# A change to a kernel

A Trainium2 kernel in raw Bass. Each change is traced through the code before it is run; then its result is given, and at the end why.

## The inputs

From the reference program:

~~~python
kernel_name = 'mk_adj_preln_d2_adj_r2_5f3689'
~~~

The reference program's inputs, by name, type and shape:

~~~text
x: float32 [4096, 128]
adj: float32 [4096, 4096]
L0_gnn_weight: float32 [128, 128]
L0_gnn_bias: float32 [128]
L1_gnn_context: float32 [4096, 256]
L1_gnn_W_common: float32 [128, 256]
L1_gnn_w_left: float32 [128]
L1_gnn_b_left: float32 []
L1_gnn_w_right: float32 [128]
L1_gnn_b_right: float32 []
~~~

## The kernel

This version passes the check below. Parts that the changes do not touch are left out, as marked.

~~~python
from contextlib import ExitStack
import concourse.bass as bass
from concourse import mybir
F32 = mybir.dt.float32
F16 = mybir.dt.float16
BF16 = mybir.dt.bfloat16
I8 = mybir.dt.int8
ALU = mybir.AluOpType
ACT = mybir.ActivationFunctionType
AX_X = mybir.AxisListType.X
RMAX = bass.bass_isa.ReduceOp.max
P = 128
Q = 32
NQ = P // Q
L = 4
CH = L * P
XSLOTS = 4
HB = 2
HALVES = L // HB
TSLOTS = 4
MIN_NORM2 = 1e-30
MAX_NORM = 1.0 - 1e-5
ARTANH_RIM = 6.103033822758835
ARTANH_CLIP = 1.0 - 1e-7
LN_EPS = 1e-5
SLOPE = 0.2
SCALE = 4096.0
class Steps:
    def __init__(self, eng, sem, base=0):
        self.eng, self.sem, self.base, self.n = eng, sem, base, 0
    def __call__(self, ins):
        self.n += 1
        ins.then_inc(self.sem, 1)
        self.eng.wait_ge(self.sem, self.base + self.n)
def bass_two_graph_layers(nc, x, adj, weight, bias, context, w_common, w_left, b_left, w_right, b_right, out):
    N, D = x.shape
    C = context.shape[1]
    NK = N // P
    NC = N // CH
    TH = NC * HALVES
    GW = 2 * D + 2
    assert D == P and NC % 2 == 0 and NC >= 4 and w_common.shape == (P, C)
    with ExitStack() as ctx:
        def sb(name, shape, dt):
            return ctx.enter_context(nc.sbuf_tensor(name, shape, dt))
        def sem(name):
            return ctx.enter_context(nc.semaphore(name))
        mask = sb("mask", [P, NC, NK, CH], I8)
        h2_room = sb("h2_room", [P, NK * D * 4], I8)
        room = sb("room", [P, NK * D * 4 + XSLOTS * CH * L * 4 + TSLOTS * CH * 4], I8)
# ... lines 51 to 55 left out
        r_col = sb("r_col", [P, NK], F32)
# ... lines 57 to 60 left out
        post = sb("post", [P, 64], F32)
        stats = sb("stats", [P, L, 6], F32)
        mv = sb("mv", [P, L, 2], F32)
        powers = sb("powers", [P, 2 * L], F32)
        def view(tensor, offset, shape, dt):
            size = {F32: 4, F16: 2, BF16: 2}[dt]
            n = 1
            for s in shape:
                n *= s
            v = tensor[:, offset:offset + n * size].bitcast(dt)
            if len(shape) == 2:
                v = v.rearrange("p (a b) -> p a b", a=shape[0])
            if len(shape) == 3:
                v = v.rearrange("p (a b c) -> p a b c", a=shape[0], b=shape[1])
            return v
        o = 0
        xt = view(room, o, [NK, D], F32)
        o += NK * D * 4
        loaded = view(room, o, [XSLOTS, L * NQ, L * Q], F32)
        o += XSLOTS * CH * L * 4
        turned = view(room, o, [TSLOTS, CH], F32)
        o = 0
        G = [None, None]
        for w in (0, 1):
            G[w] = view(room, o, [NK, GW], F16)
            o += NK * GW * 2
        pos = view(room, o, [2, L, CH], BF16)
        o += 2 * L * CH * 2
        neg = view(room, o, [2, L, CH], BF16)
        o += 2 * L * CH * 2
        edge = view(room, o, [2, HB, CH], BF16)
        o += 2 * HB * CH * 2
        nl_even = view(room, o, [CH], F32)
        h2 = view(h2_room, 0, [NK, D], F32)
        o = 0
        nl_odd = view(h2_room, o, [CH], F32)
        o += CH * 4
        summed = view(h2_room, o, [L, GW], F32)
        o += L * GW * 4
        neg_part = view(h2_room, o, [2, GW], F32)
        o += 2 * GW * 4
        y = view(h2_room, o, [L, D], F32)
        o += L * D * 4
        x1k = view(h2_room, o, [L, D], F32)
        nl = [nl_even, nl_odd]
        scratch = mask[:, :, :, :].rearrange("p c k i -> p (c k i)")
        place = [NK * CH]
        def tmp(shape):
            n = 4
            for d in shape:
                n *= d
            place[0] += n
            assert place[0] <= NC * NK * CH
            return view(scratch, place[0] - n, shape, F32)
        x_in, h, mx, cx = tmp([NK, D]), tmp([NK, D]), tmp([NK, D]), tmp([NK, C])
        W_in, WT, WTb, b_colv, hb_colv = tmp([D]), tmp([D]), tmp([1]), tmp([1]), tmp([1])
        bias_b, hb, b_sq = tmp([D]), tmp([D]), tmp([D])
# ... lines 118 to 122 left out
        ps = ctx.enter_context(nc.psum_tensor("ps", [P, 8, 512], F32))
# ... lines 124 to 127 left out
        ps_mb = ps[:, 4, 0:NK]
        ps_W, ps_v = ps[:, 5, 0:P + 1], ps[:, 5, P + 4:P + 8]
        ps_lr = ps[:, 5, 256:256 + 2 * NK]
        ps_cxT = [ps[:, 6, :], ps[:, 7, :]]
        ps_nl = ps[:, 4, 128:128 + P]
        nl_dram = nc.dram_tensor("neg_left", (NK, P), F32, kind="Internal").ap()
        weights_in, context_weights_in = sem("weights_in"), sem("context_weights_in")
        x_in_sem, cx_in = [sem(f"x_loaded_{l}") for l in range(L)], [sem(f"context_loaded_{l}") for l in range(L)]
        zeroed, ident_made, powers_made = sem("ident_zeroed"), sem("ident_made"), sem("powers_made")
        adj_in = [sem(f"adj_loaded_{s}") for s in range(XSLOTS)]
        block_turned, block_multiplied, half_signed = sem("block_turned"), sem("block_multiplied"), sem("half_signed")
        dve_step, split_step, pool_step = sem("dve_step"), sem("split_step"), sem("pool_step")
        bias_summed, bias_powers, bias_tanh, bias_ready = (sem("bias_summed"), sem("bias_powers"), sem("bias_tanh"),
                                                           sem("bias_ready"))
        small_turned, wt_copied, wtb_made = sem("small_turned"), sem("wt_copied"), sem("wtb_made")
        var0_ready, rstd0_ready, affine_ready, h_ready = (sem("var0_ready"), sem("rstd0_ready"), sem("affine_ready"),
                                                          sem("h_ready"))
        hT_turned, hT_copied, h_squared = sem("hT_turned"), sem("hT_copied"), sem("h_squared")
        mx_done, mx_squared, mx_copied = sem("mx_done"), sem("mx_squared"), sem("mx_copied")
        roots_asked, roots_done = sem("roots_asked"), sem("roots_done")
        act_asked, act_done = sem("act_asked"), sem("act_done")
# ... lines 149 to 156 left out
        relu_ready, u_squared, relu_squared = sem("relu_ready"), sem("u_squared"), sem("relu_squared")
        sums_ready, norms_ready = sem("sums_ready"), sem("norms_ready")
        shrunk_ready, tanh_ready = sem("shrunk_ready"), sem("tanh_ready")
        xk_loaded, x1_ready, x1_stored = sem("xk_loaded"), sem("x1_ready"), sem("x1_stored")
        var_ready, std_ready, norm2_ready, h2_ready = (sem("var_ready"), sem("std_ready"), sem("norm2_ready"),
                                                       sem("h2_ready"))
        nl_loaded = [sem("nl_loaded_even"), sem("nl_loaded_odd")]
        weight_cols = sem("weight_cols")
        head_ready, rest_ready, rest0_ready = sem("head_ready"), sem("rest_ready"), sem("rest0_ready")
        edge_ready, parts_ready, parts_used = sem("edge_ready"), sem("parts_ready"), sem("parts_used")
        rows_summed, neg_scaled, rows_taken = sem("rows_summed"), sem("neg_scaled"), sem("rows_taken")
        recip_ready, summed_read = sem("recip_ready"), sem("summed_read")
        y_relu, rest0_scaled = sem("y_relu"), sem("rest0_scaled")
        x1_loaded, y_ready, out_stored = sem("x1_loaded"), sem("y_ready"), sem("out_stored")
        def nodes(t):
            return t.rearrange("(s b l q) d -> s b q l d", b=NQ, l=L, q=Q)
        x_n, out_n = nodes(x), nodes(out)
        x_l, cx_l = (t.rearrange("(s b l q) d -> l b q s d", b=NQ, l=L, q=Q) for t in (x, context))
        adj_n = adj.rearrange("(s r p) (g b j) -> s g b p r j", r=CH // Q, p=Q, b=NQ, j=L * Q)
        def pick(view_, c):
            if isinstance(c, int):
                return view_[c]
            v = view_[bass.ds(c, 1)]
            names = "abdefg"[:len(v.shape) - 1]
            return v.rearrange(f"z {' '.join(names)} -> (z {names[0]}) {' '.join(names[1:])}")
        def chunked(eng, chunk):
            chunk(0, 0)
            chunk(1, 1)
            with eng.Fori(1, NC // 2) as pair:
                chunk(pair * 2, 0)
                chunk(pair * 2 + 1, 1)
        def cols(t, start, n):
            return t[:, start:start + n] if isinstance(start, int) else t[:, bass.ds(start, n)]
        def nl_count(c, parity):
            if isinstance(c, int):
                return 16 * (c // 2 + 1)
            return c * 8 + (8 if parity else 16)
        def by_l(t, l, j=None):
            v = t.rearrange("p (s l) d -> p l s d", l=L)[:, l]
            return v if j is None else v[:, j * L:(j + 1) * L]
        def cols_l(t, l, j=None):
            v = t.rearrange("p (s l) -> p l s", l=L)[:, l]
            return v if j is None else v[:, j * L:(j + 1) * L]
        groups = [(u // 2, u % 2, [L * s + u // 2 for s in range(L * (u % 2), L * (u % 2) + L)])
                  for u in range(NK // L)]
        NG = len(groups)
        assert NK // L // 2 == L
        block = ctx.enter_context(nc.Block())
        @block.sync
        def _(sp):
            for t, src, into in ((x_in, x_l, x_in_sem), (cx, cx_l, cx_in)):
                for l in range(L):
                    for b in range(NQ):
                        sp.dma_start(by_l(t, l)[b * Q:(b + 1) * Q], src[l, b]).then_inc(into[l], 16)
            def store_x1(p):
                sp.wait_ge(x1_ready, p + 1)
                os = pick(out_n, p)
                for b in range(NQ):
                    sp.dma_start(os[b], xk[b * Q:(b + 1) * Q]).then_inc(x1_stored, 16)
            def load_x(p):
                if not (isinstance(p, int) and p == 0):
                    sp.wait_ge(x1_stored, p * (16 * NQ))
                    sp.wait_ge(h2_ready, p)
                xs = pick(x_n, p)
                for b in range(NQ):
                    sp.dma_start(xk[b * Q:(b + 1) * Q], xs[b]).then_inc(xk_loaded, 16)
            def load(c, _):
                rows = pick(adj_n, c)
                for g in range(NC):
                    if not (isinstance(c, int) and c == 0 and g < XSLOTS):
                        sp.wait_ge(block_turned, c * NK + L * (g - XSLOTS + 1))
                    for b in range(NQ):
                        sp.dma_start(loaded[b * Q:(b + 1) * Q, g % XSLOTS], rows[g, b]).then_inc(
                            adj_in[g % XSLOTS], 16)
                    if g == 1 and not (isinstance(c, int) and c < 2):
                        store_x1(c - 2)
                    if g == 3 and not (isinstance(c, int) and c < 1):
                        load_x(c - 1)
            chunked(sp, load)
            store_x1(NC - 2)
            load_x(NC - 1)
            def neg_left_row(c, parity):
                sp.dma_start(nl[parity], (nl_dram[c * L:(c + 1) * L] if isinstance(c, int) else
                                          nl_dram[bass.ds(c * L, L)]).rearrange("(a l) p -> a (l p)", a=1)
                             .broadcast_to([P, CH])).then_inc(nl_loaded[parity], 16)
            def rows_out(p):
                os = pick(out_n, p)
                for b in range(NQ):
                    sp.dma_start(x1k[b * Q:(b + 1) * Q], os[b]).then_inc(x1_loaded, 16)
                sp.wait_ge(y_ready, p + 1)
                for b in range(NQ):
                    sp.dma_start(os[b], y[b * Q:(b + 1) * Q]).then_inc(out_stored, 16)
            def chunk_of_phase_2(c, parity):
                sp.wait_ge(parts_ready, c * TH - TH)
                neg_left_row(c, parity)
                rows_out(c - 2)
            sp.wait_ge(nl_stored, 16)
            sp.wait_ge(block_multiplied, NC * NK)
            sp.wait_ge(half_signed, NC * TH)
            neg_left_row(0, 0)
            store_x1(NC - 1)
            sp.wait_ge(x1_stored, NC * 16 * NQ)
            sp.wait_ge(rest_ready, NK)
            sp.wait_ge(rest0_ready, NC)
            neg_left_row(1, 1)
            with sp.Fori(1, NC // 2) as pair:
# ... lines 263 to 265 left out
            rows_out(NC - 1)
            sp.wait_ge(out_stored, NC * 16 * NQ)
        @block.gpsimd
        def _(pool):
# ... lines 270 to 282 left out
            def power(dst, src, exponent):
                n = src.shape[1]
                return nc.gpsimd.tensor_tensor(dst, src, exponent.broadcast_to([P, n]), ALU.pow)
            pool.wait_ge(bias_summed, 1)
            power(post[:, 1:2], post[:, 0:1], root)
            power(post[:, 3:4], post[:, 0:1], inv_root).then_inc(bias_powers, 1)
            for l in range(L):
                pool.wait_ge(var0_ready, l + 1)
# ... lines 291 to 301 left out
            pool.wait_ge(rmax_part, 1)
            nc.gpsimd.partition_all_reduce(post[:, 63:64], post[:, 62:63], P, RMAX).then_inc(rmax_all, 1)
            pool.wait_ge(nl_copied, 1)
            pool.dma_start(nl_dram, nlT[0:NK, :]).then_inc(nl_stored, 16)
            def norms(p):
                pool.wait_ge(sums_ready, p + 1)
                nc.gpsimd.tensor_tensor(post[:, 8:16], post[:, 0:8], powers[:], ALU.pow).then_inc(norms_ready, 1)
            def inverse_std(p):
                pool.wait_ge(var_ready, p + 1)
                nc.gpsimd.tensor_tensor(post[:, 48:52], post[:, 40:44], powers[:, 0:L], ALU.pow).then_inc(std_ready, 1)
            with pool.Fori(0, NC - 1) as p:
                norms(p)
# ... lines 314 to 318 left out
            for g in range(NC):
# ... lines 320 to 326 left out
                pool.wait_ge(head_ready, 2 * L * (g + 1))
                nc.gpsimd.tensor_tensor(G[0][:, ks, D:2 * D], scaled, G[0][:, ks, 0:D], ALU.subtract).then_inc(
                    rest0_ready, 1)
                if g == 0:
                    inverse_std(NC - 1)
            def last_steps(c, parity):
                step = Steps(pool, pool_step, c)
                pool.wait_ge(recip_ready, c + 1)
                if not (isinstance(c, int) and c == 0):
                    pool.wait_ge(out_stored, c * (16 * NQ))
                step(nc.gpsimd.tensor_tensor(y, summed[:, :, 0:D], summed[:, :, D:2 * D], ALU.add))
                ins = nc.gpsimd.tensor_tensor(y, y, post[:, 52:52 + L].unsqueeze(2).broadcast_to([P, L, D]), ALU.mult)
                ins.then_inc(summed_read, 1)
                pool.wait_ge(y_relu, c + 1)
                pool.wait_ge(x1_loaded, c * (16 * NQ) + 16 * NQ)
                nc.gpsimd.tensor_tensor(y, y, x1k, ALU.add).then_inc(y_ready, 1)
            chunked(pool, last_steps)
        @block.tensor
        def _(pe):
# ... lines 346 to 353 left out
            for hf in range(2):
                mm = pe.matmul(ps_v[:, 2 * hf:2 * hf + 2], Wc[:, hf * P:(hf + 1) * P], wlr[:, 0:2], start=True,
                               stop=True)
            mm.then_inc(v_made, 1)
            for u in range(NG + 1):
                if u < NG:
# ... lines 360 to 362 left out
                    for n, k in enumerate(groups[u][2]):
                        mm = pe.transpose(ps_hT[u % 2][:, n * P:(n + 1) * P], h[:, k, :], ident[:])
                    mm.then_inc(hT_turned, 1)
                if u >= 1:
                    t = u - 1
# ... lines 368 to 370 left out
                    for n, k in enumerate(groups[t][2]):
                        lhs = hT[:, t % 2, n * P:(n + 1) * P]
                        pe.matmul(ps_mx[t % 2][:, n, :], lhs, WT, start=True, stop=True)
                        mm = pe.matmul(ps_mb[:, k:k + 1], lhs, WTb, start=True, stop=True)
                    mm.then_inc(mx_done, 1)
            pe.wait_ge(v_copied, 1)
            for l in range(L):
                pe.wait_ge(cx_in[l], 16 * NQ)
            for u in range(NK // 2 + 1):
                if u < NK // 2:
                    if u >= 2:
                        pe.wait_ge(cx_copied, u - 1)
                    for n in range(4):
                        mm = pe.transpose(ps_cxT[u % 2][:, n * P:(n + 1) * P],
                                          cx[:, 2 * u + n // 2, (n % 2) * P:(n % 2 + 1) * P], ident[:])
                    mm.then_inc(cx_turned, 1)
                if u >= 1:
                    t = u - 1
                    pe.wait_ge(cx_copied, t + 1)
                    for n in range(4):
                        k = 2 * t + n // 2
                        mm = pe.matmul(ps_lr[:, 2 * k:2 * k + 2], cxT[:, t % 2, n * P:(n + 1) * P],
                                       vc[:, n % 2, :], start=(n % 2 == 0), stop=(n % 2 == 1))
            mm.then_inc(lr_made, 1)
            def turn_support(p):
                pe.wait_ge(support_copied, p + 1)
                if not (isinstance(p, int) and p == 0):
                    pe.wait_ge(relu_ready, p)
                    pe.wait_ge(u_squared, p)
                for l in range(L):
                    mm = pe.transpose(support[:, l, :], support_T[:, l * P:(l + 1) * P], ident[:])
                mm.then_inc(support_turned, 1)
            def product(c, parity):
                number = isinstance(c, int)
                if not number or c >= 2:
                    pe.wait_ge(support_copied, c - 1)
                for k in range(NK):
# ... lines 408 to 410 left out
                    pe.matmul(acc[parity], xt[:, k, :], turned[:, k % TSLOTS, :],
                              start=(k == 0), stop=(k == NK - 1)).then_inc(block_multiplied, 1)
                    if k == 4 and not (number and c == 0):
                        turn_support(c - 1)
                    if k == 8 and number and c == 0:
                        pe.wait_ge(nl_ready, 1)
                        pe.transpose(ps_nl[0:NK, :], sv[:, 23, :], ident[:]).then_inc(nl_turned, 1)
            chunked(pe, product)
            turn_support(NC - 1)
            def attend(c, parity):
                number = isinstance(c, int)
                for g in range(NC):
                    pe.wait_ge(parts_ready, c * TH + HALVES * (g + 1))
                    for t in range(L):
                        if g == 0 and not (number and c == 0):
                            pe.wait_ge(rows_taken, c * L + t - L + 1)
                        if g == 0 and number and c == 0:
                            if t == 0:
                                pe.wait_ge(weight_cols, 1)
                            if t == 2:
                                pe.wait_ge(sums_ready, NC)
                        for kk in range(L):
                            k = g * L + kk
                            if number and c == 0 and t == 0:
                                pe.wait_ge(head_ready, 2 * (k + 1))
                                pe.wait_ge(rest_ready, k + 1)
                                pe.wait_ge(rest0_ready, g + 1)
                            for w, part in ((0, neg), (1, pos)):
                                mm = pe.matmul(ps[:, 2 * t + w, 0:GW], part[:, g % 2, kk, t * P:(t + 1) * P],
                                               G[w][:, k, :], start=(k == 0), stop=(k == NK - 1))
                        if g == NC - 1:
                            mm.then_inc(rows_summed, 1)
                        elif t == L - 1:
                            mm.then_inc(parts_used, 1)
            chunked(pe, attend)
        @block.scalar
        def _(act):
            act.dma_start(W_in, weight).then_inc(weights_in, 16)
            act.dma_start(b_colv, bias.rearrange("(d a) -> d a", a=1)).then_inc(weights_in, 16)
            act.dma_start(bias_b, bias.rearrange("(a d) -> a d", a=1).broadcast_to([P, D])).then_inc(weights_in, 16)
            act.wait_ge(small_turned, 1)
            nc.scalar.activation(WT, ps_W[:, 0:P], ACT.Copy).then_inc(wt_copied, 1)
            act.wait_ge(bias_powers, 1)
            nc.scalar.activation(post[:, 2:3], post[:, 1:2], ACT.Tanh).then_inc(bias_tanh, 1)
            def copy_hT(u):
                act.wait_ge(hT_turned, u + 1)
                if u >= 2:
                    act.wait_ge(mx_done, u - 1)
                nc.scalar.activation(hT[:, u % 2, :], ps_hT[u % 2], ACT.Copy).then_inc(hT_copied, 1)
            def copy_mx(u):
                l, j, ks = groups[u]
                act.wait_ge(mx_done, u + 1)
                act.wait_ge(h_squared, u + 1)
                nc.scalar.activation(by_l(h, l, j), ps_mx[u % 2], ACT.Square).then_inc(mx_squared, 1)
                nc.scalar.activation(by_l(mx, l, j), ps_mx[u % 2], ACT.Copy).then_inc(mx_copied, 1)
            for u, (l, j, ks) in enumerate(groups):
                act.wait_ge(affine_ready, l + 1)
                for k in ks:
                    nc.scalar.activation(h[:, k, :], x_in[:, k, :], ACT.Relu, bias=sv[:, 3, k:k + 1],
                                         scale=sv[:, 2, k:k + 1]).then_inc(h_ready, 1)
                if u >= 1:
                    copy_hT(u - 1)
# ... lines 473 to 477 left out
            def copy_cx(u):
                act.wait_ge(cx_turned, u + 1)
                nc.scalar.activation(cxT[:, u % 2, :], ps_cxT[u % 2], ACT.Copy).then_inc(cx_copied, 1)
# ... lines 481 to 483 left out
            def some_cx(n):
                for _ in range(n):
                    copy_cx(todo.pop(0))
# ... lines 487 to 494 left out
            for k in range(NK):
                if k >= 2:
                    act.wait_ge(xt_ready, k - 1)
                nc.scalar.activation(fb[:, k % 2, :], hb, ACT.Copy, scale=sv[:, 14, k:k + 1]).then_inc(fb_ready, 1)
            def post_steps(p):
                row = p * L
                def copy():
                    act.wait_ge(block_multiplied, p * NK + NK)
                    if not (isinstance(p, int) and p == 0):
                        act.wait_ge(support_turned, p)
                    nc.scalar.activation(support_T[:], acc_of[0], ACT.Copy).then_inc(support_copied, 1)
                def squares():
                    act.wait_ge(relu_ready, p + 1)
                    nc.scalar.activation(sq1, support, ACT.Square).then_inc(u_squared, 1)
                    nc.scalar.activation(sq2, relu_u[:], ACT.Square).then_inc(relu_squared, 1)
                def tanh():
                    act.wait_ge(shrunk_ready, p + 1)
                    nc.scalar.activation(post[:, 28:32], post[:, 24:28], ACT.Tanh).then_inc(tanh_ready, 1)
                def normed():
                    act.wait_ge(norm2_ready, p + 1)
                    for l in range(L):
                        dst = (h2[:, row + l, :] if isinstance(p, int) else
                               h2[:, bass.ds(row + l, 1), :].rearrange("p o d -> p (o d)"))
                        ins = nc.scalar.activation(dst, xk[:, l, :], ACT.Relu, bias=post[:, 36 + l:37 + l],
                                                   scale=post[:, 48 + l:49 + l])
                    ins.then_inc(h2_ready, 1)
                return {0: copy, 4: squares, 8: tanh, 13: normed}
            acc_of = [None]
            def signs(c, parity):
                number = isinstance(c, int)
                acc_of[0] = acc[1 - parity]
# ... lines 526 to 529 left out
                for half in range(TH):
                    act.wait_ge(block_turned, c * NK + HB * (half + 1))
                    slots = half % HALVES * HB
                    nc.scalar.activation(mc[:, half * HB:(half + 1) * HB, :], turned[:, slots:slots + HB, :],
# ... lines 534 to 544 left out
            def edges(c, parity):
                number = isinstance(c, int)
                mc = mask[:, c] if number else mask[:, bass.ds(c, 1)].rearrange("p o k i -> p (o k) i")
                for g in range(NC):
                    if number and c == 0:
                        act.wait_ge(h2_ready, g + 1)
                        for k in range(g * L, g * L + L):
                            for w, s_col in ((0, s0_col), (1, s1_col)):
                                nc.scalar.activation(G[w][:, k, 0:D], h2[:, k, :], ACT.Copy,
                                                     scale=s_col[:, k:k + 1]).then_inc(head_ready, 1)
                    for hf in range(HALVES):
                        half = g * HALVES + hf
                        if not (number and c == 0 and half < 2):
                            act.wait_ge(parts_ready, c * TH + half - 1)
                        nc.scalar.activation(edge[:, half % 2], mc[:, half * HB:(half + 1) * HB, :],
                                             ACT.Relu).then_inc(edge_ready, 1)
                        if number and c == 0 and half in (1, 5):
                            last[8 if half == 1 else 13]()
                    if g == 0 and not (number and c == 0):
                        scale_rows(c - 1)
                    if g == NC // 2 and not (number and c == 0):
                        relu_rows(c - 1)
            def relu_rows(p):
                act.wait_ge(summed_read, p + 1)
                nc.scalar.activation(y, y, ACT.Relu).then_inc(y_relu, 1)
            def scale_rows(p):
                for t in range(L):
                    act.wait_ge(rows_summed, p * L + t + 1)
                    if not (isinstance(p, int) and p == 0 and t < 2):
                        act.wait_ge(rows_taken, p * L + t - 1)
                    nc.scalar.activation(neg_part[:, t % 2, :], ps[:, 2 * t, 0:GW], ACT.Copy,
                                         scale=cols(b_col, p * L + t, 1)).then_inc(neg_scaled, 1)
            chunked(act, edges)
            scale_rows(NC - 1)
            relu_rows(NC - 1)
        @block.vector
        def _(dve):
            v = nc.vector
            step = Steps(dve, dve_step)
            def affine0(l):
                dve.wait_ge(rstd0_ready, l + 1)
                v.scalar_tensor_tensor(out=cols_l(sv[:, 3, :], l), in0=by_l(mv0, l)[:, :, 0], scalar=-1.0,
                                       in1=cols_l(sv[:, 2, :], l), op0=ALU.mult, op1=ALU.mult).then_inc(
                    affine_ready, 1)
            for l in range(L):
# ... lines 590 to 598 left out
                step(ins)
                v.tensor_scalar(cols_l(sv[:, 0, :], l), by_l(mv0, l)[:, :, 1], LN_EPS, None, ALU.add).then_inc(
                    var0_ready, 1)
                if l == 0:
                    dve.wait_ge(weights_in, 16 * 3)
                    step(v.tensor_tensor(b_sq, bias_b, bias_b, ALU.mult))
                    step(v.reduce_sum(post[:, 0:1], b_sq, AX_X))
                    v.tensor_scalar(post[:, 0:1], post[:, 0:1], MIN_NORM2, None, ALU.max).then_inc(bias_summed, 1)
            affine0(L - 1)
            dve.wait_ge(bias_tanh, 1)
            step(v.scalar_tensor_tensor(out=post[:, 4:5], in0=post[:, 2:3], scalar=MAX_NORM, in1=post[:, 3:4],
                                        op0=ALU.min, op1=ALU.mult))
            v.tensor_scalar(hb_colv, b_colv, post[:, 4:5], None, ALU.mult).then_inc(bias_ready, 1)
            step(v.tensor_scalar(hb, bias_b, post[:, 4:5], None, ALU.mult))
            step(v.tensor_tensor(b_sq, hb, hb, ALU.mult))
# ... lines 614 to 630 left out
            def artanh_over(n, inv, dst, cap, asked):
# ... lines 632 to 634 left out
                v.tensor_scalar(lo, p, 1.0, None, ALU.add)
                v.tensor_scalar(hi, p, -1.0, 1.0, ALU.mult, ALU.add).then_inc(act_asked, 1)
                step(v.tensor_tensor(q, p, p, ALU.mult))
                step(v.tensor_scalar(s, q, 1.0 / 13, None, ALU.mult))
# ... lines 639 to 656 left out
            XY = sv[:, 16, :]
            step(v.tensor_tensor(XY, P1, MB, ALU.mult))
            step(v.tensor_scalar(XY, XY, 2.0, 1.0, ALU.mult, ALU.add))
            A, B, DEN = sv[:, 17, :], sv[:, 18, :], sv[:, 19, :]
# ... lines 661 to 681 left out
            for k in range(NK):
# ... lines 683 to 685 left out
                v.scalar_tensor_tensor(out=xt[:, k, :], in0=mx[:, k, :], scalar=T1[:, k:k + 1], in1=fb[:, k % 2, :],
                                       op0=ALU.mult, op1=ALU.add).then_inc(xt_ready, 1)
            E1, E0, EA, EB = (sv[:, n, :] for n in (16, 17, 18, 19))
            R = post[:, 63:64]
            def left_right():
                lr = ps_lr.rearrange("p (k w) -> p w k", w=2)
                dve.wait_ge(lr_made, 1)
                dve.wait_ge(context_weights_in, 16 * 5)
                v.tensor_scalar(r_col[:], lr[:, 1], wlr[:, 3:4], None, ALU.add)
                step(v.tensor_scalar(l_col[:], lr[:, 0], wlr[:, 2:3], None, ALU.add))
                v.tensor_scalar(sv[:, 23, :], l_col[:], -1.0, None, ALU.mult).then_inc(nl_ready, 1)
                v.reduce_max(post[:, 62:63], r_col[:], AX_X).then_inc(rmax_part, 1)
            def exponents():
                dve.wait_ge(nl_turned, 1)
                v.tensor_copy(nlT[0:NK, :], ps_nl[0:NK, :]).then_inc(nl_copied, 1)
                dve.wait_ge(rmax_all, 1)
                v.tensor_scalar(EA, l_col[:], R, None, ALU.add)
                step(v.tensor_scalar(E1, r_col[:], R, None, ALU.subtract))
                v.tensor_scalar(E0, E1, SLOPE, None, ALU.mult)
                step(v.tensor_scalar(EB, EA, SLOPE, None, ALU.mult))
                step(v.tensor_tensor(sv[:, 13, :], EA, EB, ALU.max))
                v.tensor_tensor(EA, EA, sv[:, 13, :], ALU.subtract)
                v.tensor_tensor(EB, EB, sv[:, 13, :], ALU.subtract).then_inc(expo_asked, 1)
            def weights():
                dve.wait_ge(expo_done, 1)
                v.tensor_copy(a_col[:], EA)
                v.tensor_copy(b_col[:], EB)
                v.tensor_scalar(s1_col[:], E1, SCALE, None, ALU.mult)
                step(v.tensor_scalar(s0_col[:], E0, SCALE, None, ALU.mult))
            at_chunk_0 = {4: left_right, 12: exponents, 24: weights}
            POST = 6
            def post_steps(p):
                first = isinstance(p, int) and p == 0
                chain = Steps(dve, dve_step, p * POST + step.n)
                UI, RN, INV, F, VN, TH_, TF, CO = (post[:, a:b] for a, b in (
                    (8, 12), (12, 16), (16, 20), (20, 24), (24, 28), (28, 32), (32, 36), (56, 60)))
                def relu():
                    dve.wait_ge(support_turned, p + 1)
                    v.tensor_scalar(relu_u[:], support, 0.0, None, ALU.max).then_inc(relu_ready, 1)
                def sums():
                    dve.wait_ge(u_squared, p + 1)
                    v.reduce_sum(post[:, 0:4], sq1, AX_X)
                    dve.wait_ge(relu_squared, p + 1)
                    chain(v.reduce_sum(post[:, 4:8], sq2, AX_X))
                    v.tensor_scalar(post[:, 0:8], post[:, 0:8], MIN_NORM2, None, ALU.max).then_inc(sums_ready, 1)
                def shrink():
                    dve.wait_ge(norms_ready, p + 1)
                    chain(v.tensor_scalar(F, UI, ARTANH_RIM, 1.0, ALU.mult, ALU.min))
                    v.tensor_tensor(VN, F, RN, ALU.mult).then_inc(shrunk_ready, 1)
                def residual():
                    dve.wait_ge(tanh_ready, p + 1)
                    v.reciprocal(INV, VN)
                    chain(v.scalar_tensor_tensor(out=TF, in0=TH_, scalar=MAX_NORM, in1=F, op0=ALU.min, op1=ALU.mult))
                    chain(v.tensor_tensor(CO, TF, INV, ALU.mult))
                    dve.wait_ge(xk_loaded, p * (16 * NQ) + 16 * NQ)
                    for l in range(L):
                        ins = v.scalar_tensor_tensor(out=xk[:, l, :], in0=relu_u[:, l, :], scalar=CO[:, l:l + 1],
                                                     in1=xk[:, l, :], op0=ALU.mult, op1=ALU.add)
                    ins.then_inc(x1_ready, 1)
                def spread():
                    dve.wait_ge(x1_ready, p + 1)
                    for l in range(L):
                        ins = v.bn_stats(stats[:, l, :], xk[:, l, :])
                    chain(ins)
                    v.memset(post[:, 61:62], 0.0)
                    for l in range(L):
                        ins = v.bn_aggr(mv[:, l, :], stats[:, l, :])
                    chain(ins)
                    v.tensor_scalar(post[:, 40:44], mv[:, :, 1], LN_EPS, None, ALU.add).then_inc(var_ready, 1)
                def affine():
                    dve.wait_ge(std_ready, p + 1)
                    if not first:
                        dve.wait_ge(h2_ready, p)
                    v.scalar_tensor_tensor(out=post[:, 36:40], in0=mv[:, :, 0], scalar=-1.0, in1=post[:, 48:52],
                                           op0=ALU.mult, op1=ALU.mult).then_inc(norm2_ready, 1)
                    chain_len[0] = chain.n
                return {6: relu, 10: sums, 14: shrink, 18: residual, 21: spread, 25: affine}
            chain_len = [0]
            def turn(c, parity):
                number = isinstance(c, int)
                steps = at_chunk_0 if number and c == 0 else post_steps(c - 1)
                for k in range(NK):
# ... lines 768 to 770 left out
                    if not (number and c == 0 and k < TSLOTS):
                        dve.wait_ge(block_multiplied, c * NK + k - TSLOTS + 1)
                        if k % HB == 0:
                            dve.wait_ge(half_signed, c * TH + (k - TSLOTS) // HB + 1)
                    v.transpose(
                        turned[:, k % TSLOTS, :].rearrange("p (l b i) -> p b l i", l=L, b=NQ),
                        loaded[:, g % XSLOTS, :, l * Q:(l + 1) * Q].rearrange("p (b l) q -> p b l q", b=NQ)).then_inc(
                        block_turned, 1)
                    if k in steps:
                        steps[k]()
            chunked(dve, turn)
            last = [f for _, f in sorted(post_steps(NC - 1).items())]
            last.pop(0)()
            last.pop(0)()
            dve.wait_ge(block_multiplied, NC * NK)
            for w, s_col in ((0, s0_col), (1, s1_col)):
                ins = v.tensor_copy(G[w][:, :, 2 * D], s_col[:])
            Steps(dve, split_step)(ins)
            for w, s_col in ((0, s0_col), (1, s1_col)):
                ins = v.tensor_tensor(G[w][:, :, 2 * D + 1], s_col[:], G[w][:, :, 2 * D], ALU.subtract)
            ins.then_inc(weight_cols, 1)
            SPLIT = TH + 1
            def split(c, parity):
                number = isinstance(c, int)
                chain = Steps(dve, split_step, c * SPLIT + 1)
                dve.wait_ge(nl_loaded[parity], nl_count(c, parity))
                for g in range(NC):
                    if number and c == 0:
                        for k in range(g * L, g * L + L):
                            dve.wait_ge(head_ready, 2 * (k + 1))
                            v.scalar_tensor_tensor(out=G[1][:, k, D:2 * D], in0=h2[:, k, :],
                                                   scalar=s1_col[:, k:k + 1], in1=G[1][:, k, 0:D],
                                                   op0=ALU.mult, op1=ALU.subtract).then_inc(rest_ready, 1)
                    for hf in range(HALVES):
                        half = g * HALVES + hf
                        dve.wait_ge(edge_ready, c * TH + half + 1)
                        if hf == 0 and g == 1 and not (number and c == 0):
                            dve.wait_ge(rows_summed, c * L)
                        elif hf == 0 and g != 1 and not (number and c == 0 and g == 0):
                            dve.wait_ge(parts_used, c * (NC - 1) + (g - 1 if g else 0))
                        for kk in range(HB):
                            k = half * HB + kk
                            ins = v.scalar_tensor_tensor(out=pos[:, g % 2, hf * HB + kk, :], in0=nl[parity],
                                                         scalar=r_col[:, k:k + 1], in1=edge[:, half % 2, kk, :],
                                                         op0=ALU.is_le, op1=ALU.mult)
                        chain(ins)
                        v.tensor_tensor(neg[:, g % 2, hf * HB:(hf + 1) * HB, :], edge[:, half % 2],
                                        pos[:, g % 2, hf * HB:(hf + 1) * HB, :], ALU.subtract).then_inc(parts_ready, 1)
                        if number and c == 0 and half in (0, 1, 2, 4):
                            last.pop(0)()
                    if g == 0 and not (number and c == 0):
                        take_rows(c - 1, chain)
                if number and c == 0:
                    chain(v.memset(post[:, 60:61], 0.0))
            def take_rows(p, chain):
                if not (isinstance(p, int) and p == 0):
                    dve.wait_ge(summed_read, p)
                for t in range(L):
                    dve.wait_ge(neg_scaled, p * L + t + 1)
                    v.scalar_tensor_tensor(out=summed[:, t, :], in0=ps[:, 2 * t + 1, 0:GW],
                                           scalar=cols(a_col, p * L + t, 1), in1=neg_part[:, t % 2, :],
                                           op0=ALU.mult, op1=ALU.add).then_inc(rows_taken, 1)
                dve.wait_ge(rows_taken, p * L + L)
                chain(v.tensor_tensor(post[:, 56:60], summed[:, :, 2 * D], summed[:, :, 2 * D + 1], ALU.add))
                v.reciprocal(post[:, 52:56], post[:, 56:60]).then_inc(recip_ready, 1)
            chunked(dve, split)
            take_rows(NC - 1, Steps(dve, split_step, NC * SPLIT + 1))
_INS = ['x', 'adj', 'L0_gnn_weight', 'L0_gnn_bias', 'L1_gnn_context', 'L1_gnn_W_common', 'L1_gnn_w_left',
        'L1_gnn_b_left', 'L1_gnn_w_right', 'L1_gnn_b_right']
_OUTS = [((4096, 128), 'float32')]
def kernel(**inputs):
    import numpy as _np
    import concourse.bacc as _bacc
    from concourse import mybir as _mybir
    from concourse.bass_utils import run_bass_kernel_spmd as _run
    nc = _bacc.Bacc("TRN2", target_bir_lowering=False, num_devices=1)
    arrays, args = {}, []
    for name in _INS:
# ... lines 849 to 852 left out
        args.append(nc.dram_tensor(f"in_{name}_dram", a.shape, _mybir.dt.from_np(a.dtype), kind="ExternalInput").ap())
    for i, (shape, dtype) in enumerate(_OUTS):
        dt = _mybir.dt.from_np(_np.dtype(dtype))
        args.append(nc.dram_tensor(f"out_{i}_dram", shape, dt, kind="ExternalOutput").ap())
# ... lines 857 to 860 left out
~~~

## The check

Each version is built for the chip and then run in the instruction-level simulator with its race detector on. The run must end, and the outputs must be finite and agree with the reference within bounds. A version can fail by a data race, a semaphore race, a deadlock, NaN or inf, wrong values, a read of memory that it has not written, or a refusal by the build. The simulator fills memory that was never written with NaN and refuses most reads of bytes that still belong to an earlier tile.

## Change 1, to the kernel above

~~~diff
--- before.py
+++ after.py
@@ -84,13 +84,13 @@
         for w in (0, 1):
             G[w] = view(room, o, [NK, GW], F16)
             o += NK * GW * 2
-        pos = view(room, o, [2, L, CH], BF16)
-        o += 2 * L * CH * 2
-        neg = view(room, o, [2, L, CH], BF16)
-        o += 2 * L * CH * 2
-        edge = view(room, o, [2, HB, CH], BF16)
-        o += 2 * HB * CH * 2
+        pos, neg = [], []
+        for slots in (pos, neg):
+            for _ in range(2):
+                slots.append(view(room, o, [L, CH], BF16))
+                o += L * CH * 2
         nl_even = view(room, o, [CH], F32)
+        assert o + CH * 4 <= room.shape[1]
         h2 = view(h2_room, 0, [NK, D], F32)
         o = 0
         nl_odd = view(h2_room, o, [CH], F32)
@@ -105,6 +105,8 @@
         nl = [nl_even, nl_odd]
         scratch = mask[:, :, :, :].rearrange("p c k i -> p (c k i)")
         place = [NK * CH]
+        for n, slots in enumerate((pos, neg, pos, neg)):
+            slots.append(view(scratch, n * L * CH * 2, [L, CH], BF16))
         def tmp(shape):
             n = 4
             for d in shape:
@@ -136,7 +138,8 @@
         zeroed, ident_made, powers_made = sem("ident_zeroed"), sem("ident_made"), sem("powers_made")
         adj_in = [sem(f"adj_loaded_{s}") for s in range(XSLOTS)]
         block_turned, block_multiplied, half_signed = sem("block_turned"), sem("block_multiplied"), sem("half_signed")
-        dve_step, split_step, pool_step = sem("dve_step"), sem("split_step"), sem("pool_step")
+        dve_step, pool_step, weight_heads, weights_summed = (sem("dve_step"), sem("pool_step"), sem("weight_heads"),
+                                                            sem("weights_summed"))
         bias_summed, bias_powers, bias_tanh, bias_ready = (sem("bias_summed"), sem("bias_powers"), sem("bias_tanh"),
                                                            sem("bias_ready"))
         small_turned, wt_copied, wtb_made = sem("small_turned"), sem("wt_copied"), sem("wtb_made")
@@ -163,7 +166,9 @@
         nl_loaded = [sem("nl_loaded_even"), sem("nl_loaded_odd")]
         weight_cols = sem("weight_cols")
         head_ready, rest_ready, rest0_ready = sem("head_ready"), sem("rest_ready"), sem("rest0_ready")
-        edge_ready, parts_ready, parts_used = sem("edge_ready"), sem("parts_ready"), sem("parts_used")
+        edges_ready, signs_ready, compared, coded = (sem("edges_ready"), sem("signs_ready"), sem("compared"),
+                                                     sem("coded"))
+        parts_ready, parts_used = sem("parts_ready"), sem("parts_used")
         rows_summed, neg_scaled, rows_taken = sem("rows_summed"), sem("neg_scaled"), sem("rows_taken")
         recip_ready, summed_read = sem("recip_ready"), sem("summed_read")
         y_relu, rest0_scaled = sem("y_relu"), sem("rest0_scaled")
@@ -191,6 +196,8 @@
             if isinstance(c, int):
                 return 16 * (c // 2 + 1)
             return c * 8 + (8 if parity else 16)
+        def slot(c, g):
+            return g % 2 if isinstance(c, int) and c == 0 else (g + 2) % 4
         def by_l(t, l, j=None):
             v = t.rearrange("p (s l) d -> p l s d", l=L)[:, l]
             return v if j is None else v[:, j * L:(j + 1) * L]
@@ -247,7 +254,7 @@
                 for b in range(NQ):
                     sp.dma_start(os[b], y[b * Q:(b + 1) * Q]).then_inc(out_stored, 16)
             def chunk_of_phase_2(c, parity):
-                sp.wait_ge(parts_ready, c * TH - TH)
+                sp.wait_ge(parts_ready, c * NC - NC)
                 neg_left_row(c, parity)
                 rows_out(c - 2)
             sp.wait_ge(nl_stored, 16)
@@ -420,7 +427,7 @@
             def attend(c, parity):
                 number = isinstance(c, int)
                 for g in range(NC):
-                    pe.wait_ge(parts_ready, c * TH + HALVES * (g + 1))
+                    pe.wait_ge(parts_ready, c * NC + g + 1)
                     for t in range(L):
                         if g == 0 and not (number and c == 0):
                             pe.wait_ge(rows_taken, c * L + t - L + 1)
@@ -436,7 +443,7 @@
                                 pe.wait_ge(rest_ready, k + 1)
                                 pe.wait_ge(rest0_ready, g + 1)
                             for w, part in ((0, neg), (1, pos)):
-                                mm = pe.matmul(ps[:, 2 * t + w, 0:GW], part[:, g % 2, kk, t * P:(t + 1) * P],
+                                mm = pe.matmul(ps[:, 2 * t + w, 0:GW], part[slot(c, g)][:, kk, t * P:(t + 1) * P],
                                                G[w][:, k, :], start=(k == 0), stop=(k == NK - 1))
                         if g == NC - 1:
                             mm.then_inc(rows_summed, 1)
@@ -552,14 +559,27 @@
                             for w, s_col in ((0, s0_col), (1, s1_col)):
                                 nc.scalar.activation(G[w][:, k, 0:D], h2[:, k, :], ACT.Copy,
                                                      scale=s_col[:, k:k + 1]).then_inc(head_ready, 1)
-                    for hf in range(HALVES):
-                        half = g * HALVES + hf
-                        if not (number and c == 0 and half < 2):
-                            act.wait_ge(parts_ready, c * TH + half - 1)
-                        nc.scalar.activation(edge[:, half % 2], mc[:, half * HB:(half + 1) * HB, :],
-                                             ACT.Relu).then_inc(edge_ready, 1)
-                        if number and c == 0 and half in (1, 5):
-                            last[8 if half == 1 else 13]()
+                    if number and c == 0:
+                        if g >= 2:
+                            act.wait_ge(parts_used, g - 1)
+                    elif number and c == 1 and g < 2:
+                        act.wait_ge(edges_ready, NC)
+                    elif g == 3:
+                        act.wait_ge(rows_summed, c * L)
+                    else:
+                        act.wait_ge(parts_used, c * (NC - 1) + g - 3 if g > 3 else
+                                    c * (NC - 1) - (NC - 1) + g + 5)
+                    nc.scalar.activation(neg[slot(c, g)], mc[:, g * L:(g + 1) * L, :], ACT.Relu,
+                                         scale=4.0).then_inc(edges_ready, 1)
+                    if g == 0:
+                        act.wait_ge(nl_loaded[parity], nl_count(c, parity))
+                    for kk in range(HB, L):
+                        k = g * L + kk
+                        ins = nc.scalar.activation(pos[slot(c, g)][:, kk, :], nl[parity], ACT.Sign, scale=-1.0,
+                                                   bias=r_col[:, k:k + 1])
+                    ins.then_inc(signs_ready, 1)
+                    if number and c == 0 and g in (0, 4):
+                        last[8 if g == 0 else 13]()
                     if g == 0 and not (number and c == 0):
                         scale_rows(c - 1)
                     if g == NC // 2 and not (number and c == 0):
@@ -785,44 +805,47 @@
             dve.wait_ge(block_multiplied, NC * NK)
             for w, s_col in ((0, s0_col), (1, s1_col)):
                 ins = v.tensor_copy(G[w][:, :, 2 * D], s_col[:])
-            Steps(dve, split_step)(ins)
+            ins.then_inc(weight_heads, 1)
+            dve.wait_ge(weight_heads, 1)
             for w, s_col in ((0, s0_col), (1, s1_col)):
                 ins = v.tensor_tensor(G[w][:, :, 2 * D + 1], s_col[:], G[w][:, :, 2 * D], ALU.subtract)
             ins.then_inc(weight_cols, 1)
-            SPLIT = TH + 1
+            def compare(c, parity, g):
+                dve.wait_ge(edges_ready, c * NC + g + 1)
+                for kk in range(HB):
+                    k = g * L + kk
+                    ins = v.tensor_scalar(pos[slot(c, g)][:, kk, :], nl[parity], r_col[:, k:k + 1], -1.0,
+                                          ALU.is_le, ALU.add)
+                ins.then_inc(compared, 1)
             def split(c, parity):
                 number = isinstance(c, int)
-                chain = Steps(dve, split_step, c * SPLIT + 1)
                 dve.wait_ge(nl_loaded[parity], nl_count(c, parity))
+                ahead = not (number and c == 0)
+                if ahead:
+                    compare(c, parity, 0)
                 for g in range(NC):
-                    if number and c == 0:
+                    pos_g, neg_g = pos[slot(c, g)], neg[slot(c, g)]
+                    if not ahead:
+                        compare(c, parity, g)
                         for k in range(g * L, g * L + L):
                             dve.wait_ge(head_ready, 2 * (k + 1))
                             v.scalar_tensor_tensor(out=G[1][:, k, D:2 * D], in0=h2[:, k, :],
                                                    scalar=s1_col[:, k:k + 1], in1=G[1][:, k, 0:D],
                                                    op0=ALU.mult, op1=ALU.subtract).then_inc(rest_ready, 1)
-                    for hf in range(HALVES):
-                        half = g * HALVES + hf
-                        dve.wait_ge(edge_ready, c * TH + half + 1)
-                        if hf == 0 and g == 1 and not (number and c == 0):
-                            dve.wait_ge(rows_summed, c * L)
-                        elif hf == 0 and g != 1 and not (number and c == 0 and g == 0):
-                            dve.wait_ge(parts_used, c * (NC - 1) + (g - 1 if g else 0))
-                        for kk in range(HB):
-                            k = half * HB + kk
-                            ins = v.scalar_tensor_tensor(out=pos[:, g % 2, hf * HB + kk, :], in0=nl[parity],
-                                                         scalar=r_col[:, k:k + 1], in1=edge[:, half % 2, kk, :],
-                                                         op0=ALU.is_le, op1=ALU.mult)
-                        chain(ins)
-                        v.tensor_tensor(neg[:, g % 2, hf * HB:(hf + 1) * HB, :], edge[:, half % 2],
-                                        pos[:, g % 2, hf * HB:(hf + 1) * HB, :], ALU.subtract).then_inc(parts_ready, 1)
-                        if number and c == 0 and half in (0, 1, 2, 4):
-                            last.pop(0)()
-                    if g == 0 and not (number and c == 0):
-                        take_rows(c - 1, chain)
-                if number and c == 0:
-                    chain(v.memset(post[:, 60:61], 0.0))
-            def take_rows(p, chain):
+                    dve.wait_ge(signs_ready, c * NC + g + 1)
+                    dve.wait_ge(compared, c * NC + g + 1)
+                    v.tensor_tensor(pos_g, pos_g, neg_g, ALU.add).then_inc(coded, 1)
+                    if ahead and 0 < g < NC - 1:
+                        compare(c, parity, g + 1)
+                    dve.wait_ge(coded, c * NC + g + 1)
+                    v.tensor_scalar(neg_g, pos_g, 3.0, None, ALU.is_equal)
+                    v.tensor_scalar(pos_g, pos_g, 4.0, None, ALU.is_ge).then_inc(parts_ready, 1)
+                    if not ahead and g < 4:
+                        last.pop(0)()
+                    if g == 0 and ahead:
+                        take_rows(c - 1)
+                        compare(c, parity, 1)
+            def take_rows(p):
                 if not (isinstance(p, int) and p == 0):
                     dve.wait_ge(summed_read, p)
                 for t in range(L):
@@ -831,10 +854,12 @@
                                            scalar=cols(a_col, p * L + t, 1), in1=neg_part[:, t % 2, :],
                                            op0=ALU.mult, op1=ALU.add).then_inc(rows_taken, 1)
                 dve.wait_ge(rows_taken, p * L + L)
-                chain(v.tensor_tensor(post[:, 56:60], summed[:, :, 2 * D], summed[:, :, 2 * D + 1], ALU.add))
+                v.tensor_tensor(post[:, 56:60], summed[:, :, 2 * D], summed[:, :, 2 * D + 1], ALU.add).then_inc(
+                    weights_summed, 1)
+                dve.wait_ge(weights_summed, p + 1)
                 v.reciprocal(post[:, 52:56], post[:, 56:60]).then_inc(recip_ready, 1)
             chunked(dve, split)
-            take_rows(NC - 1, Steps(dve, split_step, NC * SPLIT + 1))
+            take_rows(NC - 1)
 _INS = ['x', 'adj', 'L0_gnn_weight', 'L0_gnn_bias', 'L1_gnn_context', 'L1_gnn_W_common', 'L1_gnn_w_left',
         'L1_gnn_b_left', 'L1_gnn_w_right', 'L1_gnn_b_right']
 _OUTS = [((4096, 128), 'float32')]
~~~

### Trace

1. Hunks in order.
 - Layout: `edge` goes; `pos` and `neg` become lists of [L, CH] BF16 views, two each in `room`; `nl_even` moves; an assert is added.
 - Slots 2 and 3 of `pos` and `neg` are placed in `scratch` (mask) at `n * L * CH * 2`.
 - Semaphores: `split_step` and `edge_ready` go; `weight_heads`, `weights_summed`, `edges_ready`, `signs_ready`, `compared`, `coded` come. `slot(c, g)` is new.
 - SP and PE wait on `parts_ready` at NC per chunk instead of TH; PE reads `part[slot(c, g)]`.
 - ACT writes `neg` = Relu(4·mask) and `pos` rows 2..3 = Sign(r − nl); `last[...]` moves to g 0 and 4.
 - DVE: `compare` fills rows 0..1, then an add and two comparisons; `take_rows` waits on `weights_summed`.

2. Space. NK=32, NC=8, GW=258. G takes 2·32·258·2 = 33024 bytes. The four slots take 16384, ending at 49408; `nl_even` ends at 51456. `room` holds 16384+32768+8192 = 57344, so the assert holds. The mask slots cover 4·4096 = 16384 bytes, exactly mask chunk 0, and `tmp` starts at `NK * CH` = 16384. No setup tile is overlapped.

3. Do the room slots land on bytes still in use? They span 33024..49408: `loaded`, plus 256 bytes of `turned` slot 0. ACT's `copy` for p=NC-1 waits `block_multiplied` = 256, after all transposes and matmuls; the call for the last chunk sits among left-out lines. The printed G head writes over `xt` need the same order, and ACT's `copy` for p=NC-1, ahead of them in ACT's queue, gives it. `nl_even` is loaded only after SP waits `block_multiplied` NC·NK and `half_signed` NC·TH, so `turned` is dead.

4. Are the mask slots written too early? They first serve c=1, g=0 and 1: slot(1,0)=2, slot(1,1)=3. The only remaining readers of mask chunk 0 are ACT's eight Relu reads in chunk 0, and `act.wait_ge(edges_ready, NC)` waits for all eight. DVE's `compare` follows `edges_ready` 9. Nothing is read early.

5. Slot reuse.
 - Chunk 0: g≥2 waits `parts_used` g−1, i.e. PE done with g−2, the same slot.
 - c≥1: slots run 2,3,0,1,2,3,0,1. At c=1, g=2 takes slot 0, last used by chunk 0 g=6; the wait is 7−7+2+5 = 7, PE's seventh increment. g=3 takes slot 1, last used by g=7, which raises `rows_summed`; the wait is 4.
 - c=1, g=4 waits 7+4−3 = 8: chunk 1's g=0 is done.
 - c=2, g=0 waits 14−7+5 = 12 = 7+5: chunk 1's g=4. At c=7, g=7 waits 49+4: its own g=3.
 Every value names the right last reader. DVE writes a slot only after `edges_ready` for that g, so it inherits the same wait.

6. DVE hazards inside a group. The add waits `signs_ready` and `compared` at c·8+g+1. `compared` rises once per compare: for c≥1 in the order 0, 1 (after `take_rows`), then 2..7 at g=1..6, so eight per chunk and in order. `coded` is awaited before pos is read back, as the Trainium skill on VectorE demands for a same-engine read after write. Then `neg_g` reads `pos_g`, and the next instruction overwrites `pos_g` in place; the same page has the next op start only after the former pipeline drains, so that read is past. In-place operands overlap exactly rather than shifted. `parts_ready` sits on the last instruction.

7. Values. With Relu(4·mask) giving 4 on an edge (the sign write is partly left out; its name and the old 0/1 product support 1), rows 0..1 add 0 or −1, and rows 2..3 add 1, 0 or −1. Edge with nl ≤ r: 4 or 5; edge with nl > r: 3; no edge: at most 1. `is_equal` 3 and `is_ge` 4 select exactly the old neg and pos. Equality gives Sign 0, hence 4, matching `is_le`. All codes are exact in BF16.

8. New ACT reads. `r_col` as bias was written by DVE during chunk 0 of the product, long before ACT's later `block_turned` waits. `nl[parity]` is read after `nl_loaded` at `nl_count`: 16 for c=0 and 1, 32 for c=2 and 3. SP reloads it after `parts_ready` (c−1)·8, which means chunk c−2 is finished; DVE had waited on ACT's signs before that. Both readers are covered. Sign from SBUF with a [P,1] bias and immediate scale is an ordinary ACTIVATE.

9. Could chunk 0 hang through the moved `last` steps? DVE pops shrink, residual, spread, affine at g=0..3. Pool holds `inverse_std(NC - 1)` right after rest0 of g=0, so `rest0_ready` 2 needs `var_ready` 8 from spread at DVE g=2. DVE g=2 needs ACT g=2, which needs `parts_used` 1, PE's g=0, which needs only `rest0_ready` 1. So spread runs, pool goes on, PE does g=1, ACT's g=3 gets `parts_used` 2, and affine follows. ACT's `normed` at g=4 needs `parts_used` 3 and `norm2_ready` 8: both arrive. It raises `h2_ready` to 8 before g=7 asks for 8. ACT's tanh at g=0 waits for shrink, which needs only g=0's edges and signs. No cycle.

10. Later chunks. DVE does g=0, then `take_rows(c - 1)`, then compare 1. ACT does g=0, then `scale_rows(c - 1)`; that needs PE's rows of c−1, whose parts are all made. `compare` 4 stands before `parts_ready` of g=3 and needs ACT g=4, hence PE's g=0 of this chunk: its parts are ready and its rows taken. Generally compare g+1 needs PE g−3. ACT's `relu_rows` at g=4 waits for pool, fed by `recip_ready`, already issued. This moves.

11. Remaining waits. `weights_summed` rises once per `take_rows`, and the wait is p+1. `weight_heads` replaces the lone Steps call. The removed memset of `post[:, 60:61]` has no printed reader. PE's `parts_ready` c·8+g+1 and SP's count match one increment per group. PSUM accesses are unchanged.

12. Weighing: no fault was found on any printed path. The riskiest new access is ACT's write into mask chunk 0 at c=1, closed by `act.wait_ge(edges_ready, NC)`; next is the four-slot rotation, closed by the `parts_used` and `rows_summed` values. A pass is forecast, with residual doubt from left-out lines.

Verdict before the run: it passes the check (chance of passing: 86 in 100).

### Result

The version passed the check.

## Why change 1 passed

A near version deadlocked:

~~~text
DeadlockException: Deadlock detected!
simulate(): machine quiescent with 18 timeline(s) still parked — deadlock:
  core 0 I-2050: parked on SemWait { wait: SyncWait { sync_type: semaphore, id: 187, ant_name: Some("parts_ready"), wait_mode: sem_ge_imm, wait_value: Some(9), wait_reg: None }, receive_overhead_ns: 12 }
  core 0 I-3635: parked on SemWait { wait: SyncWait { sync_type: semaphore, id: 191, ant_name: Some("rows_taken"), wait_mode: sem_ge_imm, wait_value: Some(1), wait_reg: None }, receive_overhead_ns: 8 }
[cut]
~~~

From that version to this one:

~~~diff
--- before.py
+++ after.py
@@ -836,5 +836,5 @@
                     dve.wait_ge(compared, c * NC + g + 1)
                     v.tensor_tensor(pos_g, pos_g, neg_g, ALU.add).then_inc(coded, 1)
-                    if ahead and g + 1 < NC:
+                    if ahead and 0 < g < NC - 1:
                         compare(c, parity, g + 1)
                     dve.wait_ge(coded, c * NC + g + 1)
@@ -845,4 +845,5 @@
                     if g == 0 and ahead:
                         take_rows(c - 1)
+                        compare(c, parity, 1)
             def take_rows(p):
                 if not (isinstance(p, int) and p == 0):
~~~

The change holds because DVE asks for group 1 of a later chunk only after it has taken the rows of the previous chunk. ACT issues `scale_rows(c - 1)` between its g=0 and g=1 work. For t=2 that waits `rows_taken` at p·4+1, a count that only DVE's `take_rows` raises. `compare(c, parity, 1)` in turn waits for `edges_ready` at c·8+2, from ACT's g=1.

In the near version `if ahead and g + 1 < NC:` let compare 1 run at g=0, before `parts_ready` and before `take_rows`. For c=1, DVE would then wait for `edges_ready` 10 (that line is not in the cut message), while ACT waits for `rows_taken` 1. PE waits for `parts_ready` 8+0+1 = 9, the DVE increment behind compare 1. The message prints exactly the waits `parts_ready` 9 and `rows_taken` 1; naming PE and ACT as the waiters is likely, from the code.

Here `0 < g < NC - 1` skips g=0, and `compare(c, parity, 1)` stands after `take_rows(c - 1)`. The rule comes from the code: an in-order queue must not wait for work that the other engine issues behind a wait on that queue's later increment.

The trace in hindsight. The forecast was right. Step 10 decided it but only in part: it has the right order, "then `take_rows(c - 1)`, then compare 1", yet for `scale_rows` it names only "PE's rows of c−1". From t=2 on for p=0, and on every t later, `scale_rows` also waits on DVE's `rows_taken`; that wait makes the order matter.

Step 6 is false in "the next op start only after the former pipeline drains": the VectorE page adds that an op that is not held starts earlier, and these operands start in one quadrant. The simulator's pass leaves that in-place overwrite open for the chip.

The counts of steps 2, 5, 8 and 9 recount correctly. The pass settles the doubts about the mask slots and the rotation in the simulator. Steps 3 and 7 leaned on lines left out in and after `signs`. Step 9 says too little in "which needs only g=0's edges and signs": before shrink, DVE at g=0 also waits for `head_ready`, which ACT has issued by then, and shrink itself waits for `norms_ready` 8, which Pool raises in a call that is not printed.

To carry over. When a change lets one engine work a group ahead, list what the producing engine issues before that group, and check that none of its waits is met only by an instruction behind the new early wait.
